# A change to a kernel

A Trainium2 kernel in raw Bass. Each change is traced through the code before it is run; then its result is given, and at the end why.

## The inputs

From the reference program:

~~~python
kernel_name = 'mk_adj_resnorm_d4_adj_r2_0e10b4'
~~~

The reference program's inputs, by name, type and shape:

~~~text
x: float32 [32, 256, 256]
adj: int32 [256, 256]
L0_gnn_W: float32 [256, 512]
L0_gnn_b: float32 [256]
L1_gnn_Wq: float32 [256, 256]
L1_gnn_bq: float32 [256]
L1_gnn_Wk: float32 [256, 256]
L1_gnn_bk: float32 [256]
L1_gnn_Wv: float32 [256, 256]
L1_gnn_bv: float32 [256]
L1_gnn_Wo: float32 [256, 256]
L1_gnn_bo: float32 [256]
L2_gnn_W: float32 [256, 256]
L2_gnn_a_src: float32 [256]
L2_gnn_a_dst: float32 [256]
L3_gnn_Wq: float32 [256, 256]
L3_gnn_bq: float32 [256]
L3_gnn_Wk: float32 [256, 256]
L3_gnn_bk: float32 [256]
L3_gnn_Wv: float32 [256, 256]
L3_gnn_bv: float32 [256]
L3_gnn_Wo: float32 [256, 256]
L3_gnn_bo: float32 [256]
~~~

## The kernel

This version passes the check below. Parts that the changes do not touch are left out, as marked.

~~~python
import concourse.bass as bass
from concourse import mybir
from contextlib import ExitStack
F32 = mybir.dt.float32
F32R = mybir.dt.float32r
I32 = mybir.dt.int32
ACT = mybir.ActivationFunctionType
ALU = mybir.AluOpType
AX = mybir.AxisListType
P = 128
B, N, D = 32, 256, 256
NT = N // P
DT = D // P
H = 8
DH = D // H
HG = P // DH
SCALE = DH ** -0.5
EPS = 1e-5
NEG_SLOPE = 0.2
MASKED = -1.0e38
LOWEST, HIGHEST = -3.0e38, 3.0e38
WE = D + 2
HIGH, LOW = 0, 1
class Graph:
    def __init__(self, t, par):
        self.t, self.par = t, par
    def __add__(self, n):
        k = self.par + n
        return Graph(self.t + k // 2, k % 2)
    def has(self, n):
        return not isinstance(self.t, int) or 0 <= 2 * self.t + self.par + n < B
    def is_number(self, n):
        return isinstance(self.t, int) and 2 * self.t + self.par == n
    def count(self, k=1, c=0):
        return self.t * (2 * k) + (self.par * k + c)
    def turns(self, k=1, c=0):
        return self.t * k + c
def wait(eng, sem, value):
    if not isinstance(value, int) or value > 0:
        eng.wait_ge(sem, value)
HEAD = 6
# ... lines 42 to 58 left out
OPENED_AFTER = {(0, B - 1): [-2], (0, B): [-1], (1, B): [-2, -1], (2, B - 1): [-2], (2, B): [-1]}
TRANSFERS_OPENED_AFTER = {**OPENED_AFTER, (2, B): [], (2, B + 1): [-1]}
def graph_layers_kernel(nc, x, adj, L0_W, L0_b, L1_Wq, L1_bq, L1_Wk, L1_bk, L1_Wv, L1_bv, L1_Wo, L1_bo,
# ... lines 62 to 64 left out
    with ctx:
        def sb(name, shape, dt=F32):
            return ctx.enter_context(nc.sbuf_tensor(name, shape, dt))
        def sem(name):
            return ctx.enter_context(nc.semaphore(name))
# ... lines 70 to 105 left out
        src_recip = sb("src_recip", [P, 2, NT])
# ... lines 107 to 115 left out
        ps = ctx.enter_context(nc.psum_tensor("ps", [P, 8, 512], F32))
        BANK_X, BANK_O, BANK_PROJ, BANK_S, BANK_PT = 0, 1, 2, 4, 6
# ... lines 118 to 131 left out
        def weight_dst(n, p):
            if n == "0i":
                return w0[p][:, :, 0:D]
            if n == "0j":
                return w0[p][:, :, D:2 * D]
            return wt[(int(n[0]), n[1])][p][:, :, :]
        adj_loaded = sem("adj_loaded")
        weight_loaded = {n: sem(f"weight_loaded_{n}") for n in ("0i", "0j", "1", "2", "3")}
        def loaded(n):
            return (weight_loaded[n], 16) if n in weight_loaded else (weight_loaded[n[0]], 64)
# ... lines 142 to 156 left out
        def start_of_layer(eng, L):
            if L == 0:
                eng.wait_ge(prepared, 2)
            else:
                eng.wait_ge(layer_done[L - 1][0], 16 * (B // 2))
                eng.wait_ge(layer_done[L - 1][1], 16 * (B // 2))
        def part(eng):
            eng.sem_inc(apart, 1)
        def three_pass(pe_out, pairs):
            n = len(pairs) * 3
            i = 0
            for st, mv in pairs:
                for a, b in ((HIGH, HIGH), (HIGH, LOW), (LOW, HIGH)):
                    last = nc.tensor.matmul(pe_out, st[a], mv[b], start=(i == 0), stop=(i == n - 1))
                    i += 1
            return last
        N_RAW = len(raw_names)
        def prep_sync(sp):
            sp.dma_start(raw["0i"], raw_src["0i"].rearrange("(t p) d -> p t d", p=P)).then_inc(loaded("0i")[0], 16)
            sp.dma_start(adj_i, adj.rearrange("(t p) d -> p t d", p=P)).then_inc(adj_loaded, 16)
            for n in raw_names[1:]:
                sp.dma_start(raw[n], raw_src[n].rearrange("(t p) d -> p t d", p=P)).then_inc(loaded(n)[0], 16)
            sp.dma_start(raw2, L2_W.rearrange("(t p) d -> p t d", p=P)).then_inc(weight_loaded["2"], 16)
            for n, src in row_src.items():
                sp.dma_start(rows[n], src.partition_broadcast(P)).then_inc(rows_loaded, 16)
            for dst, src in ((bias_q[1], L1_bq), (bias_k[1], L1_bk), (bias_v[1], L1_bv),
                             (bias_q[3], L3_bq), (bias_k[3], L3_bk), (bias_v[3], L3_bv)):
                sp.dma_start(dst[:], src.rearrange("(t p) -> p t", p=P), allow_slow_non_contiguous=True).then_inc(rows_loaded, 16)
        columns = [(bv_rep[L][HIGH][:, dt, :], bv_rep[L][LOW][:, dt, :], bias_v[L][:, dt:dt + 1], P)
                   for L in (1, 3) for dt in range(DT)]
        N_BV = len(columns)
# ... lines 188 to 231 left out
        def prep_scalar(act):
            for i, n in enumerate(raw_names):
                act.wait_ge(wt_transposed, i + 1)
                nc.scalar.activation(weight_dst(n, HIGH), ps[:, i % 4, :].rearrange("p (t d) -> p t d", t=DT),
                                     ACT.Copy).then_inc(wt_high, 1)
            act.wait_ge(consts_ready, 2)
            act.wait_ge(rows_loaded, 16 * 11)
            for i, (high, low, col, n) in enumerate(columns):
                if i == N_BV:
                    act.wait_ge(va_ready, 1)
                nc.scalar.activation(high, zeros[:, 0:n], ACT.Identity, bias=col).then_inc(column_high, 1)
        def prep_vector(dve):
            done = [0]
            def link(ins):
                done[0] += 1
                ins.then_inc(prep_step, 1)
                dve.wait_ge(prep_step, done[0])
# ... lines 249 to 278 left out
        class Layer:
            def __init__(self, L, names):
                self.L = L
                if L != 2:
                    names = names + ["residual_ready"]
                shared = ["xt_ps", "xt_high", "xt_low", "y_ps", "y_summed", "y_stats", "y_var",
                          "var_eps_ready", "rstd_ready", "out_ready"]
                self.s = {n: sem(f"L{L}_{n}") for n in shared + names}
                self.x_loaded = [sem(f"L{L}_x_loaded{p}") for p in range(2)]
                self.stored = layer_done[L]
# ... lines 289 to 300 left out
            def store(self, sp, g):
                sp.wait_ge(self.s["out_ready"], g.count(1, 1))
                src = y_out[:, g.par, :]
                if self.L == 3:
                    sp.dma_start(out.rearrange("b (t p) d -> p (b t) d", p=P)[:, bass.ds(g.count(NT), NT), :],
                                 src.rearrange("p (t d) -> p t d", t=NT)).then_inc(self.stored[g.par], 16)
                else:
                    sp.dma_start(x_res[:, bass.ds(g.count(), 1), :].rearrange("p a n -> p (a n)"), src
                                 ).then_inc(self.stored[g.par], 16)
            def pe_transpose_x(self, pe, g):
                pe.wait_ge(self.x_loaded[g.par], g.turns(16, 16))
                wait(pe, self.s["xt_low"], g.count())
                for dt in range(DT):
                    for nt in range(NT):
                        last = nc.tensor.transpose(
                            ps[:, BANK_X, dt * N + nt * P:dt * N + (nt + 1) * P],
                            x_in[:, g.par, nt * D + dt * P:nt * D + (dt + 1) * P], ident[:])
                last.then_inc(self.s["xt_ps"], 1)
            def act_xt_high(self, act, g, xt_used):
                act.wait_ge(self.s["xt_ps"], g.count(1, 1))
                wait(act, xt_used, g.count(1, 0 if self.L in (1, 3) else -1))
                nc.scalar.activation(self.xt(g)[HIGH].rearrange("p t n -> p (t n)"), ps[:, BANK_X, :], ACT.Copy
                                     ).then_inc(self.s["xt_high"], 1)
            def dve_xt_low(self, dve, g):
                dve.wait_ge(self.s["xt_high"], g.count(1, 1))
                nc.vector.tensor_tensor(self.xt(g)[LOW].rearrange("p t n -> p (t n)"), ps[:, BANK_X, :],
                                        self.xt(g)[HIGH].bitcast(F32).rearrange("p t n -> p (t n)"),
                                        ALU.subtract).then_inc(self.s["xt_low"], 1)
            def xt(self, g):
                if self.L in (1, 3) or g.par == 0:
                    return [xt[HIGH][:], xt[LOW][:]]
                return [k_mixed[0][:, HIGH], k_mixed[0][:, LOW]]
            def y(self, g):
                return y_pair[:, g.par] if self.L in (0, 2) else y_sb
            def dve_stats(self, dve, g):
                dve.wait_ge(self.s["y_summed"], g.count(1, 1))
                for nt in range(NT):
                    last = nc.vector.bn_stats(stats[:, nt, :], self.y(g)[:, nt, :])
                last.then_inc(self.s["y_stats"], 1)
                dve.wait_ge(self.s["y_stats"], g.count(1, 1))
                wait(dve, self.s["rstd_ready"], g.count())
                if self.L in (0, 2):
                    wait(dve, self.s["shift_ready"], g.count())
                part(dve)
                for nt in range(NT):
                    last = nc.vector.bn_aggr(mean_var[:, nt, :], stats[:, nt, :])
                last.then_inc(self.s["y_var"], 1)
            def pool_rstd(self, pool, g):
                pool.wait_ge(self.s["y_var"], g.count(1, 1))
                part(pool)
                nc.gpsimd.tensor_scalar(var_eps[:], mean_var[:, :, 1], EPS, 1.0, ALU.add, ALU.mult
                                        ).then_inc(self.s["var_eps_ready"], 1)
                pool.wait_ge(self.s["var_eps_ready"], g.count(1, 1))
                wait(pool, self.s["out_ready"], g.count())
                nc.gpsimd.tensor_tensor(rstd[:], var_eps[:], minus_half[:], ALU.pow
                                        ).then_inc(self.s["rstd_ready"], 1)
            def dve_normalize(self, dve, g):
                dve.wait_ge(self.s["rstd_ready"], g.count(1, 1))
                wait(dve, self.stored[g.par], g.turns(16))
                for nt in range(NT):
                    last = nc.vector.tensor_scalar(y_out[:, g.par, nt * D:(nt + 1) * D], self.y(g)[:, nt, :],
                                                   mean_var[:, nt, 0:1], rstd[:, nt:nt + 1],
                                                   ALU.subtract, ALU.mult)
                last.then_inc(self.s["out_ready"], 1)
            def pool_shift(self, pool, g):
                nc.gpsimd.tensor_scalar(neg_mean[:], mean_var[:, :, 0], -1.0, 1.0, ALU.mult, ALU.mult
                                        ).then_inc(self.s["neg_mean_ready"], 1)
                pool.wait_ge(self.s["neg_mean_ready"], g.count(1, 1))
                pool.wait_ge(self.s["rstd_ready"], g.count(1, 1))
                nc.gpsimd.tensor_tensor(shift[:], neg_mean[:], rstd[:], ALU.mult
                                        ).then_inc(self.s["shift_ready"], 1)
            def act_normalize(self, act, g):
                act.wait_ge(self.s["shift_ready"], g.count(1, 1))
                wait(act, self.stored[g.par], g.turns(16))
                for nt in range(NT):
                    last = nc.scalar.activation(y_out[:, g.par, nt * D:(nt + 1) * D], self.y(g)[:, nt, :],
                                                ACT.Identity, bias=shift[:, nt:nt + 1], scale=rstd[:, nt:nt + 1])
                last.then_inc(self.s["out_ready"], 1)
            def x_of(self, g, tiles=slice(0, NT)):
                return x_res[:, bass.ds(g.count(), 1), tiles.start * D:tiles.stop * D].rearrange("p a n -> p (a n)")
            def pool_residual(self, pool, g, const):
                pool.wait_ge(self.x_loaded[g.par], g.turns(16, 16))
                part(pool)
                for nt in range(NT):
                    s = slice(nt * D, (nt + 1) * D)
                    last = nc.gpsimd.tensor_tensor(self.x_of(g, slice(nt, nt + 1)), x_in[:, g.par, s], const[nt],
                                                   ALU.add)
                last.then_inc(self.s["residual_ready"], 1)
        class MessagePassing(Layer):
            def __init__(self, L):
                super().__init__(L, ["m_ps", "mj_high_ready", "mj_low_ready", "mi_scaled",
                                     "neg_mean_ready", "shift_ready"])
            def sync(self, sp):
                def step(g):
                    if g.has(2):
                        self.load(sp, g + 2)
                    if g.has(-3):
                        self.store(sp, g + -3)
                return step
            def gpsimd(self, pool):
                def step(g):
                    if g.has(1):
                        self.pool_residual(pool, g + 1, [deg_b[:, nt, :] for nt in range(NT)])
                    if g.has(-2):
                        self.pool_rstd(pool, g + -2)
                        self.pool_shift(pool, g + -2)
                return step
            def tensor(self, pe):
                S = self.s
                def products(g):
                    pe.wait_ge(S["xt_high"], g.count(1, 1))
                    pe.wait_ge(S["xt_low"], g.count(1, 1))
                    wait(pe, S["mi_scaled"], g.count(1, -1))
                    for nt in range(NT):
                        last = three_pass(ps[:, 2 + 2 * g.par + nt, :],
                                          [([self.xt(g)[p][:, kt, nt * P:(nt + 1) * P] for p in (0, 1)],
                                            [w0[p][:, kt, :] for p in (0, 1)]) for kt in range(DT)])
                    last.then_inc(S["m_ps"], 1)
                def mix(g):
                    pe.wait_ge(S["mj_low_ready"], g.count(1, 1))
                    wait(pe, S["y_summed"], g.count(1, -1))
                    mj = [mj_high[:, g.par], mj_low[:, g.par]]
                    for it in range(NT):
                        last = three_pass(ps[:, 6 + g.par, it * D:(it + 1) * D],
                                          [([adj_t[p][:, jt, it * P:(it + 1) * P] for p in (0, 1)],
                                            [mj[p][:, jt, :] for p in (0, 1)]) for jt in range(NT)])
                    last.then_inc(S["y_ps"], 1)
                def step(g):
                    if g.has(1):
                        self.pe_transpose_x(pe, g + 1)
                    if g.has(0):
                        products(g)
                    if g.has(-1):
                        mix(g + -1)
                return step
            def scalar(self, act):
                S = self.s
                def step(g):
                    if g.has(1):
                        self.act_xt_high(act, g + 1, S["m_ps"])
                    if g.has(-3):
                        self.act_normalize(act, g + -3)
                    if g.has(0):
                        act.wait_ge(S["m_ps"], g.count(1, 1))
                        wait(act, S["y_ps"], g.count(1, -1))
                        nc.scalar.activation(mj_high[:, g.par],
                                             ps[:, 2 + 2 * g.par:4 + 2 * g.par, D:2 * D], ACT.Copy
                                             ).then_inc(S["mj_high_ready"], 1)
                return step
            def vector(self, dve):
                S = self.s
                def split_mj(g):
                    dve.wait_ge(S["mj_high_ready"], g.count(1, 1))
                    nc.vector.tensor_tensor(mj_low[:, g.par], ps[:, 2 + 2 * g.par:4 + 2 * g.par, D:2 * D],
                                            mj_high[:, g.par].bitcast(F32), ALU.subtract).then_inc(S["mj_low_ready"], 1)
                def scale_mi(g):
                    dve.wait_ge(S["residual_ready"], g.count(1, 1))
                    for nt in range(NT):
                        last = nc.vector.scalar_tensor_tensor(
                            out=probs[:, g.par, nt, :], in0=ps[:, 2 + 2 * g.par + nt, 0:D],
                            scalar=deg[:, nt:nt + 1], in1=self.x_of(g, slice(nt, nt + 1)),
                            op0=ALU.mult, op1=ALU.add)
                    last.then_inc(S["mi_scaled"], 1)
                def y_sum(g):
                    dve.wait_ge(S["y_ps"], g.count(1, 1))
                    dve.wait_ge(S["mi_scaled"], g.count(1, 1))
                    wait(dve, S["out_ready"], g.count(1, -1))
                    nc.vector.tensor_tensor(self.y(g).rearrange("p t d -> p (t d)"), ps[:, 6 + g.par, :],
                                            probs[:, g.par, :, :].rearrange("p t d -> p (t d)"), ALU.add
                                            ).then_inc(S["y_summed"], 1)
                def step(g):
                    if g.has(1):
                        self.dve_xt_low(dve, g + 1)
                    if g.has(-2):
                        y_sum(g + -2)
                        self.dve_stats(dve, g + -2)
                    if g.has(0):
                        split_mj(g)
                        scale_mi(g)
                return step
        class Attention(Layer):
            def __init__(self, L):
                super().__init__(L, ["q_ps", "k_ps", "v_ps", "q_high", "q_low", "k_high", "k_copied", "k_low", "v_ready",
                                     "scores_ps", "max_ready", "exp_ready",
                                     "pt_ps",
                                     "pt_even", "pt_odd",
                                     "pv_done",
                                     "recip_ready", "recip_rep_ready", "recip_t_ps", "recip_t_ready",
                                     "o_ready", "o_high", "o_low"])
                self.qz_ready = [sem(f"L{L}_qz_ready{p}") for p in range(2)]
                self.k_mixed_ready = [sem(f"L{L}_k_mixed_ready{p}") for p in range(2)]
            def sync(self, sp):
                S = self.s
# ... lines 494 to 508 left out
                def mix_k(g):
                    sp.wait_ge(S["k_low"], g.count(1, 1))
                    sp.wait_ge(S["k_copied"], g.count(1, 1))
                    for a in range(HG):
                        rows_a = slice(a * DH, (a + 1) * DH)
                        beside = slice((a ^ 1) * DH, ((a ^ 1) + 1) * DH)
                        sp.dma_start(k_mixed[g.par][beside, a % 2].bitcast(F32).rearrange("p t n -> p (t n)"),
                                     k_low_sb[rows_a].bitcast(F32).rearrange("p t n -> p (t n)")
                                     ).then_inc(self.k_mixed_ready[g.par], 16)
                def step(g):
                    if g.is_number(-2):
                        self.load(sp, g + 2)
                        self.load(sp, g + 3)
                    elif g.has(2) and not g.is_number(-1):
                        self.load(sp, g + 2)
                    if g.has(1):
                        spread_q(g + 1)
                        mix_k(g + 1)
                    if g.has(-2):
                        self.store(sp, g + -2)
                return step
            def gpsimd(self, pool):
                S = self.s
                def k_copy(g):
                    pool.wait_ge(S["k_high"], g.count(1, 1))
                    part(pool)
                    nc.gpsimd.tensor_copy(k_mixed[g.par][:, 1].rearrange("p t n -> p (t n)"),
                                          k_mixed[g.par][:, 0].bitcast(F32).rearrange("p t n -> p (t n)")
                                          ).then_inc(S["k_copied"], 1)
                def step(g):
                    if g.has(1):
                        self.pool_residual(pool, g + 1, [bias_o[self.L][:]] * NT)
                        k_copy(g + 1)
                    if g.has(-2):
                        self.pool_rstd(pool, g + -2)
                return step
            def tensor(self, pe):
                S = self.s
                W = {n: wt[(self.L, n)] for n in "qkvo"}
                def project_t(w, bank):
                    for ot in range(DT):
                        last = three_pass(ps[:, bank, ot * N:(ot + 1) * N],
                                          [([w[p][:, kt, ot * P:(ot + 1) * P] for p in (0, 1)],
                                            [xt[p][:, kt, :] for p in (0, 1)]) for kt in range(DT)])
                    return last
                def q(g):
                    pe.wait_ge(S["xt_high"], g.count(1, 1))
                    pe.wait_ge(S["xt_low"], g.count(1, 1))
                    wait(pe, S["v_ready"], g.count())
                    project_t(W["q"], BANK_PROJ).then_inc(S["q_ps"], 1)
                def k(g):
                    wait(pe, S["y_summed"], g.count(1, -2))
                    project_t(W["k"], BANK_PROJ + 1).then_inc(S["k_ps"], 1)
                def v(g, nt):
                    if nt == 0:
                        pe.wait_ge(S["q_low"], g.count(1, 1))
                    last = three_pass(ps[:, BANK_PROJ, nt * D:(nt + 1) * D],
                                      [([xt[p][:, kt, nt * P:(nt + 1) * P] for p in (0, 1)],
                                        [W["v"][p][:, kt, :] for p in (0, 1)]) for kt in range(DT)])
                    if nt == NT - 1:
                        last.then_inc(S["v_ps"], 1)
# ... lines 570 to 581 left out
                def transpose_probs(g, h):
                    pe.wait_ge(S["exp_ready"], g.count(H, h + 1))
                    wait(pe, S["pt_odd" if h % 2 else "pt_even"], g.count(H // 2, h // 2))
                    for kt in range(NT):
                        for qt in range(NT):
                            last = nc.tensor.transpose(
                                ps[:, BANK_PT + h % 2, kt * N + qt * P:kt * N + (qt + 1) * P],
                                probs[:, h % 4, qt, kt * P:(kt + 1) * P], ident[:])
                    last.then_inc(S["pt_ps"], 1)
# ... lines 591 to 604 left out
                def transpose_recip(g):
                    pe.wait_ge(S["recip_rep_ready"], g.count(1, 1))
                    wait(pe, S["recip_t_ready"], g.count())
                    if g.has(2):
                        pe.wait_ge(S["xt_low"], g.count(1, 3))
                    for ot in range(DT):
                        for qt in range(NT):
                            last = nc.tensor.transpose(
                                ps[:, BANK_X, ot * N + qt * P:ot * N + (qt + 1) * P],
                                recip_rep[:, qt, ot * P:(ot + 1) * P], ident[:])
                    last.then_inc(S["recip_t_ps"], 1)
                def project_out(g):
                    pe.wait_ge(S["o_high"], g.count(1, 1))
                    pe.wait_ge(S["o_low"], g.count(1, 1))
                    wait(pe, S["y_summed"], g.count())
                    if g.has(2):
                        pe.wait_ge(S["k_low"], g.count(1, 3))
                    for nt in range(NT):
                        last = three_pass(ps[:, BANK_PROJ + 1, nt * D:(nt + 1) * D],
                                          [([o_parts[p][:, ot, nt * P:(nt + 1) * P] for p in (0, 1)],
                                            [W["o"][p][:, ot, :] for p in (0, 1)]) for ot in range(DT)])
                    last.then_inc(S["y_ps"], 1)
                def step(g):
                    now, after, before = g.has(0), g.has(1), g.has(-1)
                    for h in range(H):
                        if now:
                            scores(g, h)
                        if h == 3 and before:
                            transpose_recip(g + -1)
                        if h == 6 and g.has(2):
                            wait(pe, S["recip_t_ready"], g.count())
                            self.pe_transpose_x(pe, g + 2)
                        if h == 2 and before:
                            pv(g + -1, 1)
                        if h == 6 and now:
                            pv(g, 0)
                        if h < 2 and before:
                            transpose_probs(g + -1, H - 2 + h)
                        if h >= 2 and now:
                            transpose_probs(g, h - 2)
                        if h == 0 and after:
                            q(g + 1)
                        if h == 1 and after:
                            k(g + 1)
                        if h in (4, 5) and after:
                            v(g + 1, h - 4)
                        if h == 7 and before:
                            project_out(g + -1)
                return step
            def scalar(self, act):
                S = self.s
                def biased(dst, bank, bias, done):
                    for ot in range(DT):
                        last = nc.scalar.activation(dst[:, ot, :], ps[:, bank, ot * N:(ot + 1) * N],
                                                    ACT.Identity, bias=bias[:, ot:ot + 1])
                    last.then_inc(done, 1)
                def q_high(g):
                    act.wait_ge(S["q_ps"], g.count(1, 1))
                    p = g + -1
                    wait(act, self.qz_ready[p.par], p.turns(32 * HG, 32 * HG))
                    biased(q_parts[:, HIGH], BANK_PROJ, bias_q[self.L], S["q_high"])
                def k_high(g):
                    act.wait_ge(S["k_ps"], g.count(1, 1))
                    biased(k_mixed[g.par][:, 0], BANK_PROJ + 1, bias_k[self.L], S["k_high"])
                def v_copy(g):
                    act.wait_ge(S["v_ps"], g.count(1, 1))
                    nc.scalar.activation(v_sb[:, g.par, :, :],
                                         ps[:, BANK_PROJ, :].rearrange("p (t d) -> p t d", t=NT), ACT.Copy
                                         ).then_inc(S["v_ready"], 1)
                def exps(g, h):
                    act.wait_ge(S["max_ready"], g.count(H, h + 1))
                    for qt in range(NT):
                        j = NT * h + qt
                        last = nc.scalar.activation(probs[:, h % 4, qt, :], probs[:, h % 4, qt, :], ACT.Exp,
                                                    bias=neg_max[:, g.par, j:j + 1], scale=-1.0,
                                                    accum_out=sums[:, g.par, j:j + 1])
                    last.then_inc(S["exp_ready"], 1)
                def pt_odd(g, h):
                    act.wait_ge(S["pt_ps"], g.count(H, h + 1))
                    wait(act, S["pv_done"], g.count(2, h // HG))
                    nc.scalar.activation(probs_t[:, h % 4, :], ps[:, BANK_PT + 1, :], ACT.Copy
                                         ).then_inc(S["pt_odd"], 1)
                def recip_t_copy(g):
                    act.wait_ge(S["recip_t_ps"], g.count(1, 1))
                    wait(act, S["o_ready"], g.count())
                    nc.scalar.activation(recip_t[:].rearrange("p t n -> p (t n)"), ps[:, BANK_X, :], ACT.Copy
                                         ).then_inc(S["recip_t_ready"], 1)
                def o_high(g):
                    act.wait_ge(S["o_ready"], g.count(1, 1))
                    wait(act, S["y_ps"], g.count())
                    nc.scalar.activation(o_parts[HIGH][:], o_t[:], ACT.Copy).then_inc(S["o_high"], 1)
                def step(g):
                    now, after, before = g.has(0), g.has(1), g.has(-1)
                    for h in range(H):
                        if h == 0 and before:
                            exps(g + -1, H - 1)
                        if h == 5 and now:
                            pt_odd(g, 3)
                        if h >= 1 and now:
                            exps(g, h - 1)
                        if h == 1 and before:
                            pt_odd(g + -1, H - 1)
                        if h == 6 and g.has(2):
                            self.act_xt_high(act, g + 2, S["v_ps"])
                        if h in (3, 7) and now:
                            pt_odd(g, h - 2)
                        if h == 1 and after:
                            q_high(g + 1)
                        if h == 4 and before:
                            recip_t_copy(g + -1)
                        if h == 5 and before:
                            o_high(g + -1)
                        if h == 2 and after:
                            k_high(g + 1)
                        if h == 5 and after:
                            v_copy(g + 1)
                return step
            def vector(self, dve):
                S = self.s
                def biased_low(low, bank, bias, high, done):
                    for ot in range(DT):
                        last = nc.vector.scalar_tensor_tensor(
                            out=low[:, ot, :], in0=ps[:, bank, ot * N:(ot + 1) * N],
                            scalar=bias[:, ot:ot + 1], in1=high[:, ot, :].bitcast(F32),
                            op0=ALU.add, op1=ALU.subtract)
                    last.then_inc(done, 1)
                def q_low(g):
                    dve.wait_ge(S["q_high"], g.count(1, 1))
                    biased_low(q_parts[:, LOW], BANK_PROJ, bias_q[self.L], q_parts[:, HIGH], S["q_low"])
                def k_low(g):
                    dve.wait_ge(S["k_high"], g.count(1, 1))
                    p = g + -1
                    wait(dve, self.k_mixed_ready[p.par], p.turns(16 * HG, 16 * HG))
                    biased_low(k_low_sb, BANK_PROJ + 1, bias_k[self.L], k_mixed[g.par][:, 0], S["k_low"])
                def masked_max(g, h):
                    dve.wait_ge(S["scores_ps"], g.count(H, h + 1))
                    wait(dve, S["pt_ps"], g.count(H, h - 3))
                    part(dve)
                    for qt in range(NT):
                        j = NT * h + qt
                        last = nc.vector.tensor_tensor_reduce(
                            probs[:, h % 4, qt, :], ps[:, BANK_S + h % 2, qt * N:(qt + 1) * N],
                            mask[:, qt, :], -SCALE, HIGHEST, ALU.add, ALU.min, neg_max[:, g.par, j:j + 1])
                    last.then_inc(S["max_ready"], 1)
                def pt_even(g, h):
                    dve.wait_ge(S["pt_ps"], g.count(H, h + 1))
                    wait(dve, S["pv_done"], g.count(2, h // HG))
                    nc.vector.tensor_copy(probs_t[:, h % 4, :], ps[:, BANK_PT, :]).then_inc(S["pt_even"], 1)
                def recip_sums(g):
                    dve.wait_ge(S["exp_ready"], g.count(H, H))
                    nc.vector.reciprocal(recip[:], sums[:, g.par, :]).then_inc(S["recip_ready"], 1)
                    dve.wait_ge(S["recip_ready"], g.count(1, 1))
                    wait(dve, S["recip_t_ps"], g.count())
                    r = recip[:].rearrange("p (h q) -> p h q", q=NT)
                    for qt in range(NT):
                        last = nc.vector.tensor_scalar(recip_rep[:, qt].rearrange("p (h d) -> p h d", h=H),
                                                       r[:, :, qt:qt + 1].to_broadcast([P, H, DH]),
                                                       defined[:, qt:qt + 1], None, ALU.mult)
                    last.then_inc(S["recip_rep_ready"], 1)
                def normalize_o(g):
                    dve.wait_ge(S["pv_done"], g.count(2, 2))
                    dve.wait_ge(S["recip_t_ready"], g.count(1, 1))
                    wait(dve, S["o_low"], g.count())
                    nc.vector.tensor_tensor(o_t[:].rearrange("p t n -> p (t n)"), ps[:, BANK_O, :],
                                            recip_t[:].rearrange("p t n -> p (t n)"), ALU.mult
                                            ).then_inc(S["o_ready"], 1)
                def o_low(g):
                    dve.wait_ge(S["o_high"], g.count(1, 1))
                    nc.vector.tensor_tensor(o_parts[LOW][:].rearrange("p t n -> p (t n)"),
                                            o_t[:].rearrange("p t n -> p (t n)"),
                                            o_parts[HIGH][:].bitcast(F32).rearrange("p t n -> p (t n)"),
                                            ALU.subtract).then_inc(S["o_low"], 1)
                def y_sum(g):
                    dve.wait_ge(S["y_ps"], g.count(1, 1))
                    dve.wait_ge(S["residual_ready"], g.count(1, 1))
                    wait(dve, S["out_ready"], g.count())
                    nc.vector.tensor_tensor(y_sb[:].rearrange("p t d -> p (t d)"), ps[:, BANK_PROJ + 1, :],
                                            self.x_of(g), ALU.add).then_inc(S["y_summed"], 1)
                def step(g):
                    now, after, before = g.has(0), g.has(1), g.has(-1)
                    for h in range(H):
                        if now:
                            masked_max(g, h)
                        if h == 0 and before:
                            pt_even(g + -1, H - 2)
                        if h in (2, 4, 6) and now:
                            pt_even(g, h - 2)
                        if h == 0 and g.has(-2):
                            y_sum(g + -2)
                        if h == 1 and before:
                            recip_sums(g + -1)
                        if h == 1 and after:
                            q_low(g + 1)
                        if h == 3 and after:
                            k_low(g + 1)
                        if h == 3 and g.has(-2):
                            self.dve_stats(dve, g + -2)
                        if h == 4 and before:
                            normalize_o(g + -1)
                        if h == 5 and before:
                            o_low(g + -1)
                        if h == 6 and g.has(2):
                            self.dve_xt_low(dve, g + 2)
                        if h == 7 and g.has(-2):
                            self.dve_normalize(dve, g + -2)
                return step
        class GraphAttention(Layer):
            def __init__(self, L):
                super().__init__(L, ["dst_ps", "max_ready", "wh_ps", "e_ends_ready", "wh_ready", "src_max",
                                     "row_max", "neg_max_ready", "summed", "logits_ready", "exp_ready",
                                     "pt_ps", "pt_ready", "recip_raw", "recip_ready",
                                     "neg_mean_ready", "shift_ready"])
            def sync(self, sp):
                def step(g):
                    if g.has(2):
                        self.load(sp, g + 2)
                    if g.has(-4):
                        self.store(sp, g + -4)
                return step
            def gpsimd(self, pool):
                def step(g):
                    if g.has(-2):
                        self.pool_rstd(pool, g + -2)
                        self.pool_shift(pool, g + -2)
                return step
            def tensor(self, pe):
                S = self.s
                def dst_rows(g):
                    pe.wait_ge(S["e_ends_ready"], g.count(1, 1))
                    wait(pe, S["max_ready"], g.count())
                    for mt in range(NT):
                        last = nc.tensor.transpose(ps[:, BANK_PROJ, mt * P:(mt + 1) * P],
                                                   e_ends[:, g.par, mt, 1:2].to_broadcast([P, P]), ident[:])
                    last.then_inc(S["dst_ps"], 1)
                def wh(g):
                    if g.is_number(0):
                        pe.wait_ge(layers[1].s["max_ready"], H * B)
                    pe.wait_ge(S["xt_high"], g.count(1, 1))
                    pe.wait_ge(S["xt_low"], g.count(1, 1))
                    wait(pe, S["wh_ready"], g.count())
                    for nt in range(NT):
                        last = three_pass(ps[:, BANK_S + nt, 0:WE],
                                          [([self.xt(g)[p][:, kt, nt * P:(nt + 1) * P] for p in (0, 1)],
                                            [w2[p][:, kt, :] for p in (0, 1)]) for kt in range(DT)])
                    last.then_inc(S["wh_ps"], 1)
                def transpose_probs(g):
                    pe.wait_ge(S["exp_ready"], g.count(1, 1))
                    wait(pe, S["pt_ready"], g.count())
                    for mt in range(NT):
                        for nt in range(NT):
                            last = nc.tensor.transpose(ps[:, BANK_O, mt * N + nt * P:mt * N + (nt + 1) * P],
                                                       probs[:, 2 + g.par, nt, mt * P:(mt + 1) * P], ident[:])
                    last.then_inc(S["pt_ps"], 1)
                def weighted_sum(g):
                    pe.wait_ge(S["pt_ready"], g.count(1, 1))
                    pe.wait_ge(S["wh_ready"], g.count(1, 1))
                    wait(pe, S["y_summed"], g.count(1, -1))
                    for nt in range(NT):
                        for mt in range(NT):
                            last = nc.tensor.matmul(ps[:, 6 + g.par, nt * D:(nt + 1) * D],
                                                    probs_t[:, 0, mt * N + nt * P:mt * N + (nt + 1) * P],
                                                    v_sb[:, g.par, mt, :], start=(mt == 0), stop=(mt == NT - 1))
                    last.then_inc(S["y_ps"], 1)
                def step(g):
                    if g.has(-1):
                        transpose_probs(g + -1)
                    if g.has(2):
                        self.pe_transpose_x(pe, g + 2)
                    if g.has(1):
                        wh(g + 1)
                    if g.has(-1):
                        weighted_sum(g + -1)
                    if g.has(1):
                        dst_rows(g + 1)
                return step
            def scalar(self, act):
                S = self.s
                def wh_copy(g):
                    act.wait_ge(S["wh_ps"], g.count(1, 1))
                    wait(act, S["y_ps"], g.count(1, -1))
                    nc.scalar.activation(v_sb[:, g.par, :, :], ps[:, BANK_S:BANK_S + NT, 0:D], ACT.Copy
                                         ).then_inc(S["wh_ready"], 1)
                def e_ends_copy(g):
                    act.wait_ge(S["wh_ps"], g.count(1, 1))
                    wait(act, S["src_max"], g.count(1, -1))
                    wait(act, S["dst_ps"], g.count(1, -1))
                    nc.scalar.activation(e_ends[:, g.par], ps[:, BANK_S:BANK_S + NT, D:WE], ACT.Copy
                                         ).then_inc(S["e_ends_ready"], 1)
                def source_sum(g):
                    act.wait_ge(S["e_ends_ready"], g.count(1, 1))
                    act.wait_ge(S["max_ready"], g.count(1, 1))
                    wait(act, S["logits_ready"], g.count())
                    for nt in range(NT):
                        last = nc.scalar.activation(probs[:, 1, nt, :], probs[:, 0, nt, :], ACT.Identity,
                                                    bias=e_ends[:, g.par, nt, 0:1])
                    last.then_inc(S["summed"], 1)
                def exps(g):
                    act.wait_ge(S["logits_ready"], g.count(1, 1))
                    act.wait_ge(S["neg_max_ready"], g.count(1, 1))
                    wait(act, S["recip_raw"], g.count(1, -1))
                    for nt in range(NT):
                        last = nc.scalar.activation(probs[:, 2 + g.par, nt, :], probs[:, 2 + g.par, nt, :],
                                                    ACT.Exp, bias=node_max[:, 2, nt:nt + 1],
                                                    accum_out=sums[:, g.par, nt:nt + 1])
                    last.then_inc(S["exp_ready"], 1)
                def step(g):
                    if g.has(0):
                        wh_copy(g)
                    if g.has(2):
                        self.act_xt_high(act, g + 2, S["wh_ps"])
                    if g.has(0):
                        exps(g)
                    if g.has(1):
                        e_ends_copy(g + 1)
                    if g.has(-3):
                        self.act_normalize(act, g + -3)
                    if g.has(1):
                        source_sum(g + 1)
                return step
            def vector(self, dve):
                S = self.s
                def masked_max(g):
                    dve.wait_ge(S["dst_ps"], g.count(1, 1))
                    wait(dve, S["summed"], g.count())
                    part(dve)
                    for nt in range(NT):
                        last = nc.vector.tensor_tensor_reduce(probs[:, 0, nt, :], ps[:, BANK_PROJ, 0:N], mask[:, nt, :],
                                                              1.0, LOWEST, ALU.add, ALU.max,
                                                              maxes[:, g.par, nt:nt + 1])
                    last.then_inc(S["max_ready"], 1)
                def pt_copy(g):
                    dve.wait_ge(S["pt_ps"], g.count(1, 1))
                    wait(dve, S["y_ps"], g.count())
                    nc.vector.tensor_scalar(probs_t[:, 0, :], ps[:, BANK_O, :], 0.0, None, ALU.max
                                            ).then_inc(S["pt_ready"], 1)
                def raw_recip(g):
                    dve.wait_ge(S["exp_ready"], g.count(1, 1))
                    nc.vector.reciprocal(src_recip[:, 0, :], sums[:, g.par, :NT]).then_inc(S["recip_raw"], 1)
                def guarded_recip(g):
                    dve.wait_ge(S["recip_raw"], g.count(1, 1))
                    nc.vector.scalar_tensor_tensor(out=src_recip[:, 1, :], in0=src_recip[:, 0, :], scalar=0.0,
                                                   in1=row_any[:], op0=ALU.max, op1=ALU.mult
                                                   ).then_inc(S["recip_ready"], 1)
                def source_max(g):
                    dve.wait_ge(S["e_ends_ready"], g.count(1, 1))
                    dve.wait_ge(S["max_ready"], g.count(1, 1))
                    nc.vector.tensor_tensor(node_max[:, 0, :], maxes[:, g.par, 0:NT], e_ends[:, g.par, :, 0], ALU.add
                                            ).then_inc(S["src_max"], 1)
                def row_max(g):
                    dve.wait_ge(S["src_max"], g.count(1, 1))
                    nc.vector.scalar_tensor_tensor(out=node_max[:, 1, :], in0=node_max[:, 0, :], scalar=NEG_SLOPE,
                                                   in1=node_max[:, 0, :], op0=ALU.mult, op1=ALU.max
                                                   ).then_inc(S["row_max"], 1)
                def negated_max(g):
                    dve.wait_ge(S["row_max"], g.count(1, 1))
                    wait(dve, S["exp_ready"], g.count())
                    nc.vector.tensor_scalar(node_max[:, 2, :], node_max[:, 1, :], -1.0, None, ALU.mult
                                            ).then_inc(S["neg_max_ready"], 1)
                def leaky(g):
                    dve.wait_ge(S["summed"], g.count(1, 1))
                    wait(dve, S["pt_ps"], g.count(1, -1))
                    nc.vector.scalar_tensor_tensor(out=probs[:, 2 + g.par].rearrange("p t n -> p (t n)"),
                                                   in0=probs[:, 1].rearrange("p t n -> p (t n)"),
                                                   scalar=NEG_SLOPE,
                                                   in1=probs[:, 1].rearrange("p t n -> p (t n)"),
                                                   op0=ALU.mult, op1=ALU.max).then_inc(S["logits_ready"], 1)
                def y_sum(g):
                    dve.wait_ge(S["y_ps"], g.count(1, 1))
                    dve.wait_ge(S["recip_ready"], g.count(1, 1))
                    wait(dve, S["out_ready"], g.count(1, -1))
                    for nt in range(NT):
                        last = nc.vector.scalar_tensor_tensor(
                            out=self.y(g)[:, nt, :], in0=ps[:, 6 + g.par, nt * D:(nt + 1) * D],
                            scalar=src_recip[:, 1, nt:nt + 1], in1=self.x_of(g, slice(nt, nt + 1)),
                            op0=ALU.mult, op1=ALU.add)
                    last.then_inc(S["y_summed"], 1)
                def step(g):
                    if g.has(0):
                        source_max(g)
                    if g.has(-2):
                        y_sum(g + -2)
                    if g.has(0):
                        row_max(g)
                        leaky(g)
                        negated_max(g)
                    if g.has(-1):
                        pt_copy(g + -1)
                        raw_recip(g + -1)
                    if g.has(2):
                        self.dve_xt_low(dve, g + 2)
                    if g.has(1):
                        masked_max(g + 1)
                    if g.has(-1):
                        guarded_recip(g + -1)
                    if g.has(-2):
                        self.dve_stats(dve, g + -2)
                return step
        layers = [MessagePassing(0), Attention(1), GraphAttention(2), Attention(3)]
        def opening(eng, L):
            before = layers[L - 1]
            if eng is nc.sync:
                for p in range(2):
                    eng.wait_ge(layer_done[L - 1][p], 16)
                eng.wait_ge(before.s["xt_ps"], B)
                if L - 1 != 2:
                    eng.wait_ge(before.s["residual_ready"], B)
            if eng is nc.tensor:
                eng.wait_ge(before.s["xt_low"], B)
                for name in {0: ["mi_scaled"], 1: ["recip_t_ready", "o_ready", "v_ready"],
                             2: ["wh_ready", "e_ends_ready", "max_ready"]}[L - 1]:
                    eng.wait_ge(before.s[name], B)
        block = ctx.enter_context(nc.Block())
        @block.sync
        def _(sp):
            prep_sync(sp)
            run_layers(sp, [layer.sync(sp) for layer in layers], opening, start_of_layer, TRANSFERS_OPENED_AFTER)
            sp.wait_ge(layer_done[3][0], 16 * (B // 2))
            sp.wait_ge(layer_done[3][1], 16 * (B // 2))
        @block.gpsimd
        def _(pool):
            prep_gpsimd(pool)
            run_layers(pool, [layer.gpsimd(pool) for layer in layers], opening, start_of_layer, OPENED_AFTER)
        @block.tensor
        def _(pe):
            prep_tensor(pe)
            run_layers(pe, [layer.tensor(pe) for layer in layers], opening, start_of_layer, OPENED_AFTER)
        @block.scalar
        def _(act):
            prep_scalar(act)
            run_layers(act, [layer.scalar(act) for layer in layers], opening, start_of_layer, OPENED_AFTER)
        @block.vector
        def _(dve):
            prep_vector(dve)
            run_layers(dve, [layer.vector(dve) for layer in layers], opening, start_of_layer, OPENED_AFTER)
_INS = ["x", "adj", "L0_gnn_W", "L0_gnn_b", "L1_gnn_Wq", "L1_gnn_bq", "L1_gnn_Wk", "L1_gnn_bk", "L1_gnn_Wv",
        "L1_gnn_bv", "L1_gnn_Wo", "L1_gnn_bo", "L2_gnn_W", "L2_gnn_a_src", "L2_gnn_a_dst", "L3_gnn_Wq",
        "L3_gnn_bq", "L3_gnn_Wk", "L3_gnn_bk", "L3_gnn_Wv", "L3_gnn_bv", "L3_gnn_Wo", "L3_gnn_bo"]
def kernel(**inputs):
    import numpy as _np
    import concourse.bacc as _bacc
    from concourse import mybir as _mybir
    from concourse.bass_utils import run_bass_kernel_spmd as _run
    nc = _bacc.Bacc("TRN2", target_bir_lowering=False, num_devices=1)
    arrays, args = {}, []
    for name in _INS:
        a = _np.ascontiguousarray(inputs[name])
        arrays[f"in_{name}"] = a
        args.append(nc.dram_tensor(f"in_{name}", a.shape, _mybir.dt.from_np(a.dtype), kind="ExternalInput").ap())
    args.append(nc.dram_tensor("out_y", (B, N, D), _mybir.dt.float32, kind="ExternalOutput").ap())
    graph_layers_kernel(nc, *args)
    r = _run(nc, [arrays], core_ids=[0])
    return r.results[0]["out_y"]
~~~

## The check

Each version is built for the chip and then run in the instruction-level simulator with its race detector on. The run must end, and the outputs must be finite and agree with the reference within bounds. A version can fail by a data race, a semaphore race, a deadlock, NaN or inf, wrong values, a read of memory that it has not written, or a refusal by the build. The simulator fills memory that was never written with NaN and refuses most reads of bytes that still belong to an earlier tile.

## Change 1, to the kernel above

~~~diff
--- before.py
+++ after.py
@@ -866,16 +866,16 @@
                                                     v_sb[:, g.par, mt, :], start=(mt == 0), stop=(mt == NT - 1))
                     last.then_inc(S["y_ps"], 1)
                 def step(g):
+                    if g.has(0):
+                        dst_rows(g)
+                    if g.has(2):
+                        self.pe_transpose_x(pe, g + 2)
                     if g.has(-1):
                         transpose_probs(g + -1)
-                    if g.has(2):
-                        self.pe_transpose_x(pe, g + 2)
                     if g.has(1):
                         wh(g + 1)
                     if g.has(-1):
                         weighted_sum(g + -1)
-                    if g.has(1):
-                        dst_rows(g + 1)
                 return step
             def scalar(self, act):
                 S = self.s
@@ -910,16 +910,16 @@
                 def step(g):
                     if g.has(0):
                         wh_copy(g)
+                    if g.has(-3):
+                        self.act_normalize(act, g + -3)
+                    if g.has(0):
+                        source_sum(g)
                     if g.has(2):
                         self.act_xt_high(act, g + 2, S["wh_ps"])
+                    if g.has(1):
+                        e_ends_copy(g + 1)
                     if g.has(0):
                         exps(g)
-                    if g.has(1):
-                        e_ends_copy(g + 1)
-                    if g.has(-3):
-                        self.act_normalize(act, g + -3)
-                    if g.has(1):
-                        source_sum(g + 1)
                 return step
             def vector(self, dve):
                 S = self.s
@@ -939,9 +939,11 @@
                                             ).then_inc(S["pt_ready"], 1)
                 def raw_recip(g):
                     dve.wait_ge(S["exp_ready"], g.count(1, 1))
+                    wait(dve, S["recip_ready"], g.count())
                     nc.vector.reciprocal(src_recip[:, 0, :], sums[:, g.par, :NT]).then_inc(S["recip_raw"], 1)
                 def guarded_recip(g):
                     dve.wait_ge(S["recip_raw"], g.count(1, 1))
+                    wait(dve, S["y_summed"], g.count())
                     nc.vector.scalar_tensor_tensor(out=src_recip[:, 1, :], in0=src_recip[:, 0, :], scalar=0.0,
                                                    in1=row_any[:], op0=ALU.max, op1=ALU.mult
                                                    ).then_inc(S["recip_ready"], 1)
@@ -980,24 +982,23 @@
                     last.then_inc(S["y_summed"], 1)
                 def step(g):
                     if g.has(0):
-                        source_max(g)
-                    if g.has(-2):
-                        y_sum(g + -2)
-                    if g.has(0):
-                        row_max(g)
-                        leaky(g)
-                        negated_max(g)
+                        masked_max(g)
                     if g.has(-1):
                         pt_copy(g + -1)
                         raw_recip(g + -1)
+                    if g.has(0):
+                        source_max(g)
+                        row_max(g)
+                    if g.has(0):
+                        leaky(g)
+                        negated_max(g)
                     if g.has(2):
                         self.dve_xt_low(dve, g + 2)
-                    if g.has(1):
-                        masked_max(g + 1)
+                    if g.has(-2):
+                        y_sum(g + -2)
+                        self.dve_stats(dve, g + -2)
                     if g.has(-1):
                         guarded_recip(g + -1)
-                    if g.has(-2):
-                        self.dve_stats(dve, g + -2)
                 return step
         layers = [MessagePassing(0), Attention(1), GraphAttention(2), Attention(3)]
         def opening(eng, L):
~~~

### Trace

1. Hunks in order.
 - PE `step`: `dst_rows` moves from `dst_rows(g + 1)` at the end to `dst_rows(g)` at the front (bank 2, `e_ends`, `dst_ps`). `pe_transpose_x(g + 2)` (bank 0) now precedes `transpose_probs(g + -1)` (bank 1).
 - ACT `step`: order is now `wh_copy(g)`, `act_normalize(g-3)`, `source_sum(g)`, `act_xt_high(g+2)`, `e_ends_copy(g+1)`, `exps(g)`.
 - `raw_recip`: added wait on `recip_ready`, for `src_recip[:, 0]`.
 - `guarded_recip`: added wait on `y_summed`, for `src_recip[:, 1]`.
 - DVE `step`: `masked_max(g)`, `pt_copy(g-1)`, `raw_recip(g-1)`, `source_max(g)`, `row_max(g)`, `leaky(g)`, `negated_max(g)`, `dve_xt_low(g+2)`, `y_sum(g-2)`, `dve_stats(g-2)`, `guarded_recip(g-1)`.
 No buffer, shape or operand changes. `load` and `run_layers` are not printed.

2. First trips. Step -2: PE transposes x of 0, ACT and DVE make its halves. Step -1: `pe_transpose_x(1)`, `wh(0)`; ACT `act_xt_high(1)`, `e_ends_copy(0)`; DVE `dve_xt_low(1)`. Step 0: `dst_rows(0)` needs `e_ends_ready` ≥ 1, which step -1 supplies. `masked_max(0)` needs `dst_ps` ≥ 1. `source_sum(0)` needs `max_ready` ≥ 1. `leaky(0)` needs `summed` ≥ 1. `exps(0)` needs `logits_ready` and `neg_max_ready` ≥ 1. The chain runs forward.

3. Can a middle trip, g=10, form a cycle? PE: `dst_rows(10)` waits `e_ends_ready` 11 (ACT step 9) and `max_ready` 10 (DVE step 9). `pe_transpose_x(12)` waits `xt_low` 12 (DVE step 9). `transpose_probs(9)` waits `exp_ready` 10 (end of ACT step 9) and `pt_ready` 9 (DVE step 9). `wh(11)` waits `wh_ready` 11, the first item of ACT step 10. `weighted_sum(9)` waits `pt_ready` 10, from `pt_copy(9)`, which needs only `pt_ps` 10 and `y_ps` 9.

4. ACT at g=10: `wh_copy(10)` waits `wh_ps` 11 (PE step 9) and `y_ps` 9 (PE step 9). `act_normalize(7)` waits `shift_ready` 8, from Pool step 9, fed by `dve_stats(7)` in DVE step 9; its store wait is `turns(16)`, covering graph 5, stored by sync in step 9 after `out_ready` 6. `source_sum(10)` waits `max_ready` 11, the first DVE item. `act_xt_high(12)` waits `xt_ps` 13, second on PE, and `wh_ps` 11. `e_ends_copy(11)` waits `wh_ps` 12, `src_max` 10 and `dst_ps` 10. `exps(10)` waits `recip_raw` 9, from DVE step 9. None waits on a later item.

5. DVE at g=10: `leaky(10)` waits `summed` 11, third on ACT, and `pt_ps` 9. `negated_max(10)` waits `exp_ready` 10, from ACT step 9; `exps(10)` is not what it asks for. `dve_xt_low(12)` waits `xt_high` 13, which ACT reaches before needing `wh(11)`. `y_sum(8)` waits `y_ps` 9, `recip_ready` 9 and `out_ready` 7, which `act_normalize(6)` gave in ACT step 9. `dve_stats(8)` waits `rstd_ready` 8 and `shift_ready` 8, both Pool step 9. Pool's `pool_rstd(8)` asks for `out_ready` 8, given by `act_normalize(7)` early in ACT step 10. No cycle is left.

6. Do the two added waits block themselves? `raw_recip(9)`: `g.count()` gives `recip_ready` ≥ 9, from `guarded_recip(8)` in step 9. `guarded_recip(9)`: `y_summed` ≥ 9, from `y_sum(8)`, issued earlier in the same step. For graph 0 both values are 0 and `wait` omits them. For graph 31, step 32 has `y_sum(30)` before `guarded_recip(31)`, reaching 31. They are satisfiable.

7. Does `y_sum(8)` read the right reciprocal now that it sits after `raw_recip(9)`? It reads slot 1, still `guarded_recip(8)`'s; `raw_recip(9)` writes slot 0. `guarded_recip(9)` overwrites slot 1 only after `y_summed` ≥ 9. Values stay those of graph 8.

8. Is `e_ends` overwritten early, with `e_ends_copy(11)` writing parity 1 last used by graph 9? `source_max(9)` is covered by `src_max` 10 and `dst_rows(9)` by `dst_ps` 10. `source_sum(9)` has no direct wait, but `source_sum(10)` just before waited `logits_ready` 10, and `leaky(9)` had waited `summed` 10. This closes by completion, not by issue order.

9. Banks 4 and 5: could `wh(11)` overwrite columns D:WE before `e_ends_copy(10)` reads them? That copy is in ACT step 9; `wh(11)` waits `wh_ready` 11, from the later `wh_copy(10)`. The Trainium skill's page on PSUM states that the ScalarE queue is strict FIFO, so the later copy's completion covers the earlier. Bank 2: `dst_rows(10)` waits `max_ready` 10, the reader's completion. Bank 1: `pt_ready` 9 precedes `transpose_probs(9)`. Banks 6 and 7: `weighted_sum(9)` writes bank 7 after `y_summed` ≥ 8, so `y_sum(7)` has left it, while `y_sum(8)` reads bank 6. Bank 0: `xt_low` 12 covers both readers.

10. Same-engine hazards on VectorE. The Trainium skill's page on VectorE warns that the DRAIN does not make a same-engine read-after-write safe. `row_max` waits `src_max`; `negated_max` waits `row_max`; `guarded_recip` waits `recip_raw`. For reuse: `row_max(10)` rewrites slot 1 that `negated_max(9)` read; `raw_recip(9)` waited `exp_ready` 10, and `exps(9)` had waited `neg_max_ready` 10. `source_max(10)` rewrites slot 0 after `negated_max(9)` waited `row_max` 10. `bn_stats` for graph 8 rewrites `stats` after the `y_summed` 9 wait, whose completion is later in the queue than `bn_aggr(7)`.

11. `probs` and others. Slot 0: `masked_max(10)` waits `summed` 10. Slot 1: `source_sum(10)` waits `logits_ready` 10. Slot 2 (parity 0): `leaky(10)` waits `pt_ps` 9, after graph 8's transpose. `node_max[:, 2]`: `exp_ready` 10 before rewriting. `sums` parity 0: `exps(10)` waits `recip_raw` 9. `probs_t`: `pt_copy(9)` waits `y_ps` 9. `v_sb` parity 0: `y_ps` 9. The `xt` pair: `wh_ps` 11 before graph 12 replaces graph 10.

12. Entry from layer 1: bank 2 and `probs` slot 0 are now first touched in step 0 instead of -1, thus later. `v_ready` ≥ B in `opening` covers bank 2's old reader. `wh(0)` keeps its `layers[1].s["max_ready"]` wait.

13. Exit into layer 3: `OPENED_AFTER` puts its step -2 after layer 2's step 31. Its PE `opening` asks for `max_ready` ≥ 32, and `masked_max(31)` has moved to DVE step 31. Does PE stall forever? `dst_rows(31)` heads PE step 31, before that wait, and `masked_max(31)` heads DVE step 31, before any layer 3 item. It is met. Layer 3's `q(0)` in bank 2 therefore follows the last reader. `wh_ready` and `e_ends_ready` ≥ 32 come from ACT steps 31 and 30. DVE's layer 3 `probs` writes in its step 0 follow `leaky(31)` and `pt_copy(31)`. The exact interleave in `run_layers` is unseen, but the printed opening tables are unchanged.

14. Weighing: no cycle, unordered reuse or changed value was found. The riskiest accesses are the slot 1 overwrite by `guarded_recip`, closed by `wait(dve, S["y_summed"], g.count())`, and the layer 3 opening on bank 2, closed by the `max_ready` wait that step 31 now feeds. The forecast is a pass, with residual doubt in the unseen `run_layers`.

Verdict before the run: it passes the check (chance of passing: 91 in 100).

### Result

The version passed the check. It also gave the right result on a Trainium2 chip.

## Why change 1 passed

A near version failed with a data race:

~~~text
RaceCondition: Single-core race (core 0)
READ(src_recip) without proper synchronization with prior op WRITE(src_recip) which is DVE instruction #2049, but this READ is only synchronized with DVE instructions through #2048.
Prior Instruction I-9315 : DVE TensorScalarPtr wait:S[L2_recip_raw]>=2 out=[dt.float32@src_recip_set+2:[[4, 128], [1, 2]]] in=[dt.float32@src_recip_set:[[4, 128], [1, 2]], 0, dt.float32@row_any_set:[[2, 128], [1, 2]]] op0=AluOpType.max reverse0=False op1=AluOpType.mult reverse1=False apply_transpose=False is_tensor_scalar_addr=False is_scalar_tensor_tensor=True is_tensor_tensor_scan=False negate_second_output=False  update:S[L2_recip_ready]++1
[cut]
~~~

From that version to this one:

~~~diff
--- before.py
+++ after.py
@@ -940,7 +940,9 @@
                 def raw_recip(g):
                     dve.wait_ge(S["exp_ready"], g.count(1, 1))
+                    wait(dve, S["recip_ready"], g.count())
                     nc.vector.reciprocal(src_recip[:, 0, :], sums[:, g.par, :NT]).then_inc(S["recip_raw"], 1)
                 def guarded_recip(g):
                     dve.wait_ge(S["recip_raw"], g.count(1, 1))
+                    wait(dve, S["y_summed"], g.count())
                     nc.vector.scalar_tensor_tensor(out=src_recip[:, 1, :], in0=src_recip[:, 0, :], scalar=0.0,
                                                    in1=row_any[:], op0=ALU.max, op1=ALU.mult
@@ -988,6 +990,4 @@
                         source_max(g)
                         row_max(g)
-                    if g.has(-1):
-                        guarded_recip(g + -1)
                     if g.has(0):
                         leaky(g)
@@ -998,4 +998,6 @@
                         y_sum(g + -2)
                         self.dve_stats(dve, g + -2)
+                    if g.has(-1):
+                        guarded_recip(g + -1)
                 return step
         layers = [MessagePassing(0), Attention(1), GraphAttention(2), Attention(3)]
~~~

The riskiest access is slot 1 of `src_recip`, which has a single copy. `y_sum(g-2)` must read it before `guarded_recip(g-1)` replaces it. In the passing `step`, `y_sum(g + -2)` is issued first, and `wait(dve, S["y_summed"], g.count())` makes the overwrite wait for that read to complete.

The near version issued `guarded_recip(g + -1)` before `leaky`, and so ahead of `y_sum`. The message's prior write waits `L2_recip_raw>=2`, so it is graph 1's, in step 2. The write goes to slot 1, which only `y_sum` reads, so the reader is `y_sum(0)`, next in step 2. It asks for `recip_ready` ≥ 1, which covers graph 0's write but not #2049. #2048 is the DVE instruction just before #2049, likely `row_max(2)`, whose completion `negated_max(2)` had waited for. It would also use graph 1's reciprocal for graph 0. Had only the new waits been added at the old place, `guarded_recip(1)` would wait for `y_summed` ≥ 1 from an instruction behind it on its own queue (not run), so the move is what cures the fault.

The added `recip_ready` wait protects slot 0 in the same way: `raw_recip(9)` waits for `guarded_recip(8)` to finish reading. The deciding rule is that `y_sum` must follow its own graph's write and precede the next one; it comes from the code, and the message confirms the ordering part.

The trace in hindsight. Step 7 decided it: `y_sum(8)` reads slot 1 while it still holds graph 8's value, and `guarded_recip(9)` waits for `y_summed` ≥ 9. Step 6 showed that both added waits can be met, through graph 31 in step 32; recounting gives the same values. Step 14 credits the `y_summed` wait alone, though the order in steps 6 and 7 matters as much. Steps 13 and 14 leaned on the left-out `run_layers`; the pass, in the simulator and on the chip, settles that doubt for this build and these inputs.

To carry over. When a software-pipelined step is reordered around a buffer with one copy, check that the older graph's read is issued before the newer graph's write. Then check that a wait, direct or through other engines' waits, or an explicit drain orders the write after that read's completion, and that the wait does not depend on an item behind it on its own queue.
